# A change to a kernel

A Trainium2 kernel in Tile for eight cores. Each change is traced through the code before it is run; then its result is given, and at the end why.

## The inputs

From the reference program:

~~~python
kernel_name = 'mk_macaron_d1_jaxref_r8_55cd96'
~~~

The reference program's inputs, by name, type and shape, before any split over the cores:

~~~text
L0_attn_x: bfloat16 [8, 512, 128]
L0_attn_w_qkv: bfloat16 [3072, 128]
L0_attn_w_fproj: bfloat16 [64, 32]
L0_attn_b_fproj: bfloat16 [64]
L0_attn_w_out: bfloat16 [128, 1024]
L0_attn_b_out: bfloat16 [128]
L0_ffn_gate_w: bfloat16 [8, 128]
L0_ffn_we_gate: bfloat16 [8, 128, 128]
L0_ffn_we_up: bfloat16 [8, 128, 128]
L0_ffn_we_down: bfloat16 [8, 128, 128]
L0_ffn_ws_gate: bfloat16 [256, 128]
L0_ffn_ws_up: bfloat16 [256, 128]
L0_ffn_ws_down: bfloat16 [128, 256]
~~~

## The kernel

This version passes the check below.

~~~python
import math
from contextlib import ExitStack
import numpy as np
import concourse.bass as bass
import concourse.tile as tile
from concourse import mybir
FP32 = mybir.dt.float32
BF16 = mybir.dt.bfloat16
FP16 = mybir.dt.float16
ACT = mybir.ActivationFunctionType
ALU = mybir.AluOpType
AX = mybir.AxisListType
ENG = mybir.EngineType
T = 4
H = 16
E = 8
CAP = math.ceil(1.25 * 4096 * 2 / 8)
def input_shard_spec():
    eight = ("core_a", "core_b", "hbm")
    return {
        "L0_attn_x": (eight, None, None),
        "L0_attn_w_qkv": (eight, None),
        "L0_attn_w_out": (None, eight),
        "L0_ffn_we_gate": (eight, None, None),
        "L0_ffn_we_up": (eight, None, None),
        "L0_ffn_we_down": (eight, None, None),
    }
def _tables():
    n, d = 512, 64
    freqs = np.float32(10000.0) ** (-np.arange(0, d, 2, dtype=np.float32) / np.float32(d))
    pos = np.arange(n, dtype=np.float32)
    ang = (pos[:, None] * freqs).astype(np.float32)
    sin = np.repeat(np.sin(ang), 2, axis=-1)
    cos = np.repeat(np.cos(ang), 2, axis=-1)
    ff = np.arange(1, 17, dtype=np.float32)
    pf = (pos[:, None] * ff).astype(np.float32)
    four = np.concatenate([np.sin(pf), np.cos(pf)], axis=-1)
    perm = np.array([4 * (j % 128) + j // 128 for j in range(n)])
    cosT = np.tile(cos[perm].T, (2, 1))
    sinT = np.tile(sin[perm].T, (2, 1))
    fourT = np.concatenate([four[perm].T, np.ones((1, n))], axis=0)
    return cosT.astype(np.float16), sinT.astype(np.float16), fourT.astype(np.float16)
def kernel(tc, ins, outs):
    nc = tc.nc
    out = outs[0]
    import ml_dtypes
    x = ins["L0_attn_x"]
    groups = [list(range(8))]
    cosT, sinT, fourT = _tables()
    lt_np = np.zeros((64, 128), np.float16)
    for c in range(8):
        lt_np[8 * c : 8 * c + c] = 1.0
    rope_d = nc.inline_tensor(np.concatenate([cosT, sinT], axis=1), "rope")
    four_d = nc.inline_tensor(fourT, "four")
    lt_d = nc.inline_tensor(lt_np, "ltm")
    pid = nc.sync.partition_id()
    with ExitStack() as st:
        cp = st.enter_context(tc.tile_pool(name="const", bufs=1))
        wp = st.enter_context(tc.tile_pool(name="work", bufs=2))
        ps = st.enter_context(tc.tile_pool(name="ps", bufs=2, space=bass.MemoryType.PSUM))
        st.enter_context(
            tc.manual_schedule(engines={ENG.PE, ENG.Activation, ENG.DVE, ENG.Pool, ENG.SP})
        )
        def bankA(shape, dt=FP32, name="a"):
            return ps.tile(shape, dt, tag="A", name=name)
        def bankB(shape, dt=FP32, name="b"):
            return ps.tile(shape, dt, tag="B", name=name)
        def bankC(shape, dt=FP32, name="c"):
            return ps.tile(shape, dt, tag="C", name=name)
        mm = nc.tensor.matmul
        warm = cp.tile([128, 512], BF16, name="warm")
        nc.vector.memset(warm[:], 0.0)
        xb = cp.tile([128, T, 128], BF16, name="xb")
        nc.sync.dma_start(out=xb[:], in_=x[0, :, :].rearrange("(p t) d -> p t d", t=T))
        nc.scalar.preload_act_table_set("natural_log_exp_and_others")
        id32 = cp.tile([128, 128], FP32, name="id32_sb")
        nc.gpsimd.memset(id32[:], 0.0)
        nc.gpsimd.affine_select(
            out=id32[:], in_=id32[:], compare_op=ALU.not_equal, fill=1.0, base=0, pattern=[[-1, 128]], channel_multiplier=1
        )
        idb = cp.tile([128, 128], BF16, name="idb")
        nc.vector.tensor_copy(idb[:], id32[:])
        ident = idb[:]
        id16 = cp.tile([128, 128], FP16, name="id16")
        nc.vector.tensor_copy(id16[:], id32[:])
        ident16 = id16[:]
        ones16t = cp.tile([128, 128], FP16, name="ones16t")
        nc.vector.memset(ones16t[:], 1.0)
        ones16 = ones16t[:]
        tri = cp.tile([128, 128], FP16, name="tri_sb")
        nc.gpsimd.affine_select(
            out=tri[:], in_=ones16, compare_op=ALU.is_gt, fill=0.0, base=0, pattern=[[1, 128]], channel_multiplier=-1
        )
        tris = tri[:]
        def load_rows(name, n, eng):
            t = cp.tile([128, n, 128], BF16, name="raw_" + name)
            src = ins["L0_ffn_" + name]
            ap = src[:, :] if len(src.shape) == 2 else src[:, :, :].rearrange("e i h -> (e i) h")
            eng.dma_start(out=t[:], in_=ap.rearrange("(p n) h -> p n h", n=n))
            return t
        r_weg = load_rows("we_gate", 1, nc.sync)
        r_weu = load_rows("we_up", 1, nc.sync)
        r_wsg = load_rows("ws_gate", 2, nc.sync)
        r_wsu = load_rows("ws_up", 2, nc.sync)
        gw = cp.tile([8, 128], BF16, name="gw")
        nc.sync.dma_start(out=gw[:], in_=ins["L0_ffn_gate_w"][:, :])
        r_wed = load_rows("we_down", 1, nc.sync)
        r_wo = cp.tile([128, 128], BF16, name="raw_wo")
        nc.sync.dma_start(out=r_wo[:], in_=ins["L0_attn_w_out"][:, :])
        r_qkv = cp.tile([128, 3, 128], BF16, name="raw_qkv")
        nc.sync.dma_start(out=r_qkv[:], in_=ins["L0_attn_w_qkv"][:, :].rearrange("(n p) h -> p n h", p=128))
        r_wsd = cp.tile([128, 256], BF16, name="raw_wsd")
        nc.sync.dma_start(out=r_wsd[:], in_=ins["L0_ffn_ws_down"][:, :])
        ltc = cp.tile([8, 128], FP16, name="ltc")
        nc.sync.dma_start(out=ltc[:], in_=lt_d[bass.ds(pid * 8, 8), :])
        rope = cp.tile([128, 1024], FP16, name="rope_sb")
        nc.sync.dma_start(out=rope[:], in_=rope_d[:, :])
        four = cp.tile([33, 512], FP16, name="four_sb")
        nc.sync.dma_start(out=four[:], in_=four_d[:, :])
        wf = cp.tile([128, 33], BF16, name="wf")
        for k in range(2):
            nc.sync.dma_start(out=wf[k * 64 : (k + 1) * 64, 0:32], in_=ins["L0_attn_w_fproj"][:, :])
            nc.sync.dma_start(out=wf[k * 64 : (k + 1) * 64, 32:33], in_=ins["L0_attn_b_fproj"][:].unsqueeze(1))
        bo = cp.tile([128, 128], BF16, name="bo")
        nc.sync.dma_start(out=bo[:], in_=ins["L0_attn_b_out"][:].unsqueeze(0).to_broadcast([128, 128]))
        V = cp.tile([128, T, H, 65], BF16, name="V")
        nc.gpsimd.memset(V[:, :, :, 64:65], 1.0)
        eps = cp.tile([128, 1], FP32, name="eps")
        nc.gpsimd.memset(eps[:], 1e-5)
        pw = bankA([128, 512], name="pw")
        def pe_warm(n):
            for _ in range(n):
                mm(pw[:], warm[:, 0:128], warm[:], start=True, stop=True)
        def rsqrt(dst, var):
            n = var.shape[-1]
            ve = wp.tile([128, n], FP32, tag="ve%d" % n, bufs=4, name="ve")
            nc.scalar.activation(ve[:], var, ACT.Ln, bias=eps[:])
            nc.scalar.activation(dst, ve[:], ACT.Exp, scale=-0.5)
        class LnRouter:
            def __init__(self, srcs, name):
                self.srcs = srcs
                mv = self.mv = wp.tile([128, T, 2], FP32, tag="mv", name="mv")
                s6 = wp.tile([128, T, 6], FP32, tag="s6r", name="s6r")
                for t in range(T):
                    nc.vector.bn_stats(s6[:, t, :], srcs[t])
                for t in range(T):
                    nc.vector.bn_aggr(mv[:, t, :], s6[:, t, :])
                self.rstd = wp.tile([128, T], FP32, tag="rstd", name="rstd")
                rsqrt(self.rstd[:], mv[:, :, 1])
                self.xn = [wp.tile([128, 128], FP32, tag="xn%d" % t, name="xn") for t in range(T)]
                self.x16 = cp.tile([128, 512], FP16, name="x16_" + name)
                self.xlo = cp.tile([128, 512], FP16, name="xlo_" + name)
                self.pt = {}
            def bias(self):
                self.nb = wp.tile([128, T], FP32, tag="nb", name="nb")
                nc.vector.scalar_tensor_tensor(self.nb[:], self.mv[:, :, 0], -1.0, self.rstd[:], ALU.mult, ALU.mult)
            def norm(self, t, act=False, eng=nc.vector):
                if act:
                    nc.scalar.activation(
                        self.xn[t][:], self.srcs[t], ACT.Identity, scale=self.rstd[:, t : t + 1], bias=self.nb[:, t : t + 1]
                    )
                else:
                    eng.tensor_scalar(
                        self.xn[t][:], self.srcs[t], self.mv[:, t, 0:1], self.rstd[:, t : t + 1], ALU.subtract, ALU.mult
                    )
            def turn(self, k):
                pt = self.pt[k] = bankC([128, 2, 128], name="ptx")
                for j in range(2):
                    nc.tensor.transpose(pt[:, j, :], self.xn[2 * k + j][:], id32[:])
            def high(self, k, act=False):
                sl = slice(k * 256, (k + 1) * 256)
                flat = self.pt[k][:].rearrange("p t d -> p (t d)")
                (nc.scalar.copy if act else nc.vector.tensor_copy)(self.x16[:, sl], flat)
            def low(self, k):
                sl = slice(k * 256, (k + 1) * 256)
                flat = self.pt[k][:].rearrange("p t d -> p (t d)")
                nc.vector.tensor_tensor(self.xlo[:, sl], flat, self.x16[:, sl], ALU.subtract)
        class W:
            pass
        w = W()
        class Router:
            def __init__(self, x16, xlo, name):
                self.name = name
                pl = self.pl = bankC([128, T, 8], name="pl")
                for t in range(T):
                    sl = slice(t * 128, (t + 1) * 128)
                    mm(pl[:, t, :], x16[:, sl], w.gate[:], start=True, stop=False)
                    mm(pl[:, t, :], xlo[:, sl], w.gate[:], start=False, stop=True)
            def choose(self):
                self.choose_a()
                self.choose_b()
            def choose_a(self):
                lg = self.lg = wp.tile([128, T, 8], FP32, tag="lg", name="lg")
                nc.vector.tensor_copy(lg[:], self.pl[:])
                self.mx = mx = wp.tile([128, T, 8], FP32, tag="mx", name="mx")
                for t in range(T):
                    nc.vector.max(mx[:, t, :], lg[:, t, :])
            def choose_b(self):
                lg, mx = self.lg, self.mx
                mask = self.mask = wp.tile([128, T, 8], FP16, tag="mask", name="mask")
                nc.vector.tensor_tensor(mask[:], lg[:], mx[:, :, 1:2].to_broadcast([128, T, 8]), ALU.is_ge)
                pre = self.pre = wp.tile([128, T + 1, 8], FP16, tag="pre", name="pre")
                with nc.allow_low_precision("small integers"):
                    nc.vector.reduce_sum(pre[:, T, :], mask[:].rearrange("p t e -> p e t"), axis=AX.X)
                nc.gpsimd.memset(pre[:, 0, :], 0.0)
            def count(self):
                self.pc = bankC([1, 8], name="pc")
                mm(self.pc[:], ones16[:, 0:1], self.pre[:, T, :], start=True, stop=True)
            def share(self):
                mine = cp.tile([1, 8], FP16, name="mine_" + self.name)
                nc.vector.tensor_copy(mine[:], self.pc[:])
                every = self.every = cp.tile([8, 8], FP16, name="every_" + self.name)
                with tc.collective(replica_groups=groups, shared_outs=[every[:]], sems=1) as cc:
                    (recv,) = cc.sems
                    cc.remote_dma_broadcast_einops(every[:], mine[:], remote_sem=recv, repeat="R p f -> S (R p) f")
                    cc.wait_inc(recv, 16, acquire=[every[:]])
            def prefix(self):
                for t in range(T - 1):
                    nc.gpsimd.tensor_tensor(self.pre[:, t + 1, :], self.pre[:, t, :], self.mask[:, t, :], ALU.add)
            def weights(self):
                s12 = wp.tile([128, T, 1], FP32, tag="s12", name="s12")
                nc.vector.tensor_tensor(s12[:], self.mx[:, :, 0:1], self.mx[:, :, 1:2], ALU.add)
                z = wp.tile([128, T, 8], FP32, tag="z", name="z")
                nc.vector.scalar_tensor_tensor(
                    z[:], self.lg[:], 2.0, s12[:].to_broadcast([128, T, 8]), ALU.mult, ALU.subtract
                )
                th = self.th = wp.tile([128, T, 8], FP32, tag="th", name="th")
                nc.scalar.activation(th[:], z[:], ACT.Tanh, scale=0.5)
            def weights2(self):
                w2 = wp.tile([128, T, 8], FP32, tag="w2", name="w2")
                nc.gpsimd.tensor_scalar(w2[:], self.th[:], 0.5, 0.5, ALU.mult, ALU.add)
                self.comb = wp.tile([128, T, 8], FP32, tag="comb", name="comb")
                nc.gpsimd.tensor_tensor(self.comb[:], w2[:], self.mask[:], ALU.mult)
            def positions(self):
                pp = self.pp = bankC([128, T, 8], name="pp")
                bc = lambda a, n: a.unsqueeze(1).to_broadcast([n, T, 8])
                mm(pp[:], tris, bc(self.pre[:, T, :], 128), start=True, stop=False)
                mm(pp[:], ident16, self.pre[:, 0:T, :], start=False, stop=False)
                mm(pp[:], ltc[:], bc(self.every[:], 8), start=False, stop=True)
                self.ck = wp.tile([128, T, 8], FP32, tag="ck", name="ck")
                nc.vector.scalar_tensor_tensor(self.ck[:], pp[:], float(CAP), self.comb[:], ALU.is_lt, ALU.mult)
        gl = {}
        def glu_mm(j, x16):
            if j < 3 or j % 2 == 0:
                gu = bankA([128, 2, 512], name="gu")
                pg, pu = gu[:, 0, :], gu[:, 1, :]
            else:
                pg, pu = bankB([128, 512], name="pg")[:], bankC([128, 512], name="pu")[:]
            wg = w.sg[:, j, :] if j < 2 else wex[:, j - 2, 0, :]
            wu = w.su[:, j, :] if j < 2 else wex[:, j - 2, 1, :]
            mm(pg, wg, x16[:], start=True, stop=True)
            mm(pu, wu, x16[:], start=True, stop=True)
            gl[j] = (pg, pu)
        def glu_silu(j, pool=False):
            pg, pu = gl[j]
            sg = wp.tile([128, 512], FP16, tag="sg", bufs=4, name="sg")
            nc.scalar.activation(sg[:], pg, ACT.Silu)
            if pool:
                u = wp.tile([128, 512], FP16, tag="u", name="u")
                nc.scalar.copy(u[:], pu)
                pu = u[:]
            gl[j] = (sg, pu)
        def glu_h(j, hs, pool=False):
            sg, pu = gl[j]
            h = wp.tile([128, 512], FP16, tag="h%d" % j, bufs=1, name="h")
            (nc.gpsimd if pool else nc.vector).tensor_tensor(h[:], pu, sg[:], ALU.mult)
            hs[j] = h
        def glu(j, x16, hs, pool=False):
            glu_mm(j, x16)
            glu_silu(j, pool)
            glu_h(j, hs, pool)
        def down_mm(t, hs):
            sl = slice(t * 128, (t + 1) * 128)
            eo = [bankB([128, 4, 128], name="eo"), bankC([128, 4, 128], name="eo")]
            for e in range(8):
                mm(eo[e // 4][:, e % 4, :], hs[2 + e][:, sl], dwo[:, e, 0, :], start=True, stop=True)
            return eo
        def down_scale(t, eo, ck, act):
            sc = [wp.tile([128, 4, 128], FP16, tag="sc%d" % k, name="sc") for k in range(2)]
            for k in range(2):
                if k == 1 and act:
                    for e in range(4):
                        nc.scalar.mul(sc[1][:, e, :], eo[1][:, e, :], ck[:, t, 4 + e : 5 + e])
                else:
                    sl = slice(4 * k, 4 * k + 4)
                    nc.vector.tensor_tensor(
                        sc[k][:], eo[k][:], ck[:, t, sl].unsqueeze(2).to_broadcast([128, 4, 128]), ALU.mult
                    )
            return sc
        def down_shared(t, hs, resid):
            sl = slice(t * 128, (t + 1) * 128)
            py = bankA([128, 128], name="py")
            for j in range(2):
                mm(py[:], hs[j][:, sl], w.sd[:, j, :], start=(j == 0), stop=False)
            if resid is not None:
                mm(py[:], ident, resid, start=False, stop=False)
            return py
        def down_acc(py, sc):
            for e in range(8):
                mm(py[:], ident, sc[e // 4][:, e % 4, :], start=False, stop=(e == 7))
        w.gate = cp.tile([128, 8], BF16, name="T_gate")
        w.sg = cp.tile([128, 2, 128], BF16, name="T_sg")
        w.su = cp.tile([128, 2, 128], BF16, name="T_su")
        w.sd = cp.tile([128, 2, 128], BF16, name="T_sd")
        exmine = cp.tile([128, 2, 128], BF16, name="exmine")
        dwomine = cp.tile([128, 2, 128], BF16, name="dwomine")
        wmine = cp.tile([128, 6, 128], BF16, name="wmine")
        wex = cp.tile([128, 8, 2, 128], BF16, name="wex")
        dwo = cp.tile([128, 8, 2, 128], BF16, name="dwo")
        wall = cp.tile([128, 8, 6, 128], BF16, name="wall")
        def turn(*srcs):
            pt = bankB([128, len(srcs), 128], BF16, name="pt")
            for j, a in enumerate(srcs):
                nc.tensor.transpose(pt[:, j, :], a, ident)
            return pt
        def t_attn():
            pt = turn(*(r_qkv[:, j, :] for j in range(3)))
            nc.vector.tensor_copy(wmine[:, 0:3, :], pt[:])
            rv = wmine[:, 3:6, :].rearrange("p c (h i) -> p c h i", h=2)
            sv = wmine[:, 0:3, :].rearrange("p c (h i two) -> p c h i two", h=2, two=2)
            nc.gpsimd.tensor_scalar(rv[:, :, :, 0:32], sv[:, :, :, :, 1], -1.0, 0.0, ALU.mult, ALU.add)
            nc.gpsimd.tensor_copy(rv[:, :, :, 32:64], sv[:, :, :, :, 0])
        def share(dst, src):
            with tc.collective(replica_groups=groups, shared_outs=[dst[:]], sems=1) as cc:
                (recv,) = cc.sems
                cc.remote_dma_broadcast_einops(
                    dst[:].rearrange("p r c d -> p r (c d)"), src[:].rearrange("p c d -> p (c d)"),
                    remote_sem=recv, repeat="R p f -> S p R f",
                )
                cc.wait_inc(recv, 16, acquire=[dst[:]])
        def block(g):
            return wall[:, g // 3, g % 3, :]
        def rblock(g):
            return wall[:, g // 3, 3 + g % 3, :]
        pe_warm(5)
        pex = turn(r_weg[:, 0, :], r_weu[:, 0, :])
        nc.scalar.copy(exmine[:], pex[:])
        share(wex, exmine)
        pts = turn(r_wsg[:, 0, :], r_wsg[:, 1, :], r_wsu[:, 0, :], r_wsu[:, 1, :])
        l0 = LnRouter([xb[:, t, :] for t in range(T)], "f1")
        nc.scalar.preload_act_table(ACT.Silu)
        pe_warm(2)
        l0.norm(0)
        l0.norm(1)
        l0.norm(3, eng=nc.gpsimd)
        l0.norm(2)
        l0.turn(0)
        pg = bankB([128, 8], BF16, name="pg")
        nc.tensor.transpose(pg[:], gw[:], ident[0:8, 0:8])
        l0.turn(1)
        pe_warm(1)
        nc.vector.tensor_copy(w.sg[:], pts[:, 0:2, :])
        nc.scalar.copy(w.su[:], pts[:, 2:4, :])
        nc.scalar.copy(w.gate[:], pg[:])
        l0.high(0)
        l0.high(1, True)
        l0.low(0)
        l0.low(1)
        pdo = turn(r_wed[:, 0, :], r_wo[:])
        nc.scalar.mul(dwomine[:, 0, :], pdo[:, 0, :], 0.5)
        nc.scalar.copy(dwomine[:, 1, :], pdo[:, 1, :])
        x16, xlo = l0.x16, l0.xlo
        hs = {}
        glu_mm(0, x16)
        glu_silu(0)
        r1 = Router(x16, xlo, "f1")
        glu_mm(1, x16)
        r1.choose_a()
        glu_h(0, hs)
        glu_silu(1)
        r1.choose_b()
        share(dwo, dwomine)
        glu_mm(2, x16)
        r1.count()
        glu_silu(2)
        glu_h(1, hs)
        r1.share()
        glu_mm(3, x16)
        t_attn()
        share(wall, wmine)
        glu_silu(3)
        glu_h(2, hs)
        glu_mm(4, x16)
        glu_silu(4, True)
        glu_h(3, hs)
        glu_h(4, hs, True)
        glu_mm(5, x16)
        glu_silu(5)
        r1.weights()
        glu_h(5, hs)
        r1.prefix()
        r1.weights2()
        glu_mm(6, x16)
        glu_silu(6, True)
        glu_h(6, hs, True)
        psd = turn(*(r_wsd[:].rearrange("p (q j) -> p j q", j=2)[:, j, :] for j in range(2)))
        glu_mm(7, x16)
        glu_silu(7)
        glu_h(7, hs)
        nc.vector.tensor_scalar(w.sd[:], psd[:], 0.5, None, ALU.mult)
        glu_mm(8, x16)
        glu_silu(8)
        glu_h(8, hs)
        r1.positions()
        pf = bankB([33, 128], BF16, name="pf")
        nc.tensor.transpose(pf[:], wf[:], ident)
        wfT = cp.tile([33, 128], BF16, name="wfT")
        nc.scalar.copy(wfT[:], pf[:])
        glu_mm(9, x16)
        glu_silu(9)
        glu_h(9, hs)
        nc.scalar.preload_act_table_set("natural_log_exp_and_others")
        fenc = cp.tile([128, 512], FP16, name="fenc")
        pfe = bankA([128, 512], name="pfe")
        mm(pfe[:], wfT[:], four[:], start=True, stop=True)
        nc.scalar.copy(fenc[:], pfe[:])
        x1 = cp.tile([128, T, 128], FP32, name="x1")
        xa = cp.tile([128, T, 128], FP16, name="xa")
        xaT = cp.tile([128, 512], FP16, name="xaT")
        mv1 = cp.tile([128, T, 2], FP32, name="mv1")
        rstd1 = cp.tile([128, T], FP32, name="rstd1")
        def ln1_a(t, py):
            s6 = wp.tile([128, 6], FP32, tag="s6", bufs=4, name="s6")
            nc.vector.bn_stats(s6[:], py[:])
            nc.vector.bn_aggr(mv1[:, t, :], s6[:])
        def ln1_r(t, n):
            rsqrt(rstd1[:, t : t + n], mv1[:, t : t + n, 1])
        def ln1_x(t, py):
            nc.scalar.copy(x1[:, t, :], py[:])
        def ln1_n(k, src):
            nc.vector.tensor_scalar(
                xa[:, k, :], src, mv1[:, k, 0:1], rstd1[:, k : k + 1], ALU.subtract, ALU.mult
            )
        def ln1_c(t):
            pt = bankB([128, 128], FP16, name="ptn")
            nc.tensor.transpose(pt[:], xa[:, t, :], ident16)
            nc.scalar.copy(xaT[:, t * 128 : (t + 1) * 128], pt[:])
        pvs = {}
        def proj_v(t):
            pv = pvs[t] = bankA([128, 2, 512], name="pv")
            for k in range(2):
                for b in range(4):
                    mm(pv[:, k, b * 128 : (b + 1) * 128], xaT[:, t * 128 : (t + 1) * 128], block(16 + 4 * k + b), start=True, stop=True)
        def copy_v(t):
            nc.scalar.copy(V[:, t, :, 0:64], pvs[t][:].rearrange("p k (h d) -> p (k h) d", d=64))
        ck = r1.ck
        eo0 = down_mm(0, hs)
        eo1 = down_mm(1, hs)
        sc0 = down_scale(0, eo0, ck, False)
        py0 = down_shared(0, hs, xb[:, 0, :])
        down_acc(py0, sc0)
        sc1 = down_scale(1, eo1, ck, True)
        eo2 = down_mm(2, hs)
        py1 = down_shared(1, hs, xb[:, 1, :])
        down_acc(py1, sc1)
        ln1_a(0, py0)
        ln1_x(0, py0)
        sc2 = down_scale(2, eo2, ck, False)
        ln1_a(1, py1)
        ln1_x(1, py1)
        eo3 = down_mm(3, hs)
        py2 = down_shared(2, hs, xb[:, 2, :])
        down_acc(py2, sc2)
        ln1_r(0, 2)
        sc3 = down_scale(3, eo3, ck, True)
        ln1_n(0, x1[:, 0, :])
        ln1_n(1, x1[:, 1, :])
        ln1_a(2, py2)
        ln1_r(2, 1)
        ln1_x(2, py2)
        py3 = down_shared(3, hs, xb[:, 3, :])
        down_acc(py3, sc3)
        ln1_c(0)
        ln1_c(1)
        ln1_n(2, x1[:, 2, :])
        ln1_a(3, py3)
        ln1_r(3, 1)
        ln1_n(3, py3[:])
        proj_v(0)
        ln1_c(2)
        ln1_x(3, py3)
        ln1_c(3)
        attnT = cp.tile([128, 8, 512], FP16, name="attnT")
        recs = cp.tile([128, H, T], FP32, name="recs")
        rot = {}
        def proj_mm(c, which):
            g = c + (8 if which == 0 else 0)
            p1 = bankB([128, 512], name="p1")
            mm(p1[:], block(g), xaT[:], start=True, stop=True)
            p2 = bankB([128, 512], name="p2")
            mm(p2[:], rblock(g), xaT[:], start=True, stop=True)
            return p1, p2
        def rope_mul(p, k):
            t = wp.tile([128, 512], FP16, tag="t%d" % k, bufs=3, name="t")
            nc.vector.tensor_tensor(t[:], p[k][:], rope[:, 512 * k : 512 * k + 512], ALU.mult)
            return t
        def proj(c, which):
            p = proj_mm(c, which)
            return rope_mul(p, 0), rope_mul(p, 1)
        def rope_f(tt, eng):
            t1f = wp.tile([128, 512], FP16, tag="t1f", bufs=3, name="t1f")
            eng.tensor_tensor(t1f[:], tt[0][:], fenc[:], ALU.add)
            return t1f, tt[1]
        def rope_add(c, which, tt, eng):
            r = wp.tile([128, 512], FP16, tag="r%d" % which, bufs=3, name="r")
            eng.tensor_tensor(r[:], tt[0][:], tt[1][:], ALU.add)
            rot[c, which] = r
        Ps = {}
        def scores(c, kt, shift=None):
            S = bankA([128, 2, 512], name="S")
            kr, qr = rot[c, 0], rot[c, 1]
            for h2 in range(2):
                rows = slice(h2 * 64, (h2 + 1) * 64)
                mm(S[:, h2, :], kr[rows, kt * 128 : (kt + 1) * 128], qr[rows, :], start=True, stop=shift is None)
                if shift is not None:
                    mm(S[:, h2, :], shift[0][:], shift[1][:, h2, :], start=False, stop=True)
            if kt == 0:
                Ps[c] = wp.tile([128, T, 2, 512], BF16, tag="P", name="P")
            return S
        def expo(c, kt, S):
            nc.scalar.activation(Ps[c][:, kt, :, :], S[:], ACT.Exp, scale=0.125)
        aos = {}
        pos = {}
        def pv(c, h2, kts=range(T)):
            hh = 2 * c + h2
            if 0 in kts:
                pos[c, h2] = bankC([128, T, 65], name="po")
            po = pos[c, h2]
            for kt in kts:
                for qt in range(T):
                    mm(
                        po[:, qt, :], Ps[c][:, kt, h2, qt * 128 : (qt + 1) * 128], V[:, kt, hh, :],
                        start=(kt == 0 and qt == 0), stop=(kt == T - 1), skip_group_check=True,
                    )
        def recip(c, h2):
            nc.vector.reciprocal(recs[:, 2 * c + h2, :], pos[c, h2][:, :, 64])
        def norm(c, h2):
            if h2 == 0:
                aos[c] = wp.tile([128, T, 128], FP16, tag="ao", name="ao")
            nc.vector.tensor_tensor(
                aos[c][:, :, h2 * 64 : (h2 + 1) * 64], pos[c, h2][:, :, 0:64],
                recs[:, 2 * c + h2, :].unsqueeze(2).to_broadcast([128, T, 64]), ALU.mult,
            )
        backs = {}
        def back_T(c):
            pt = (bankC if c < 6 else bankA)([128, T, 128], FP16, name="pt")
            for t in range(T):
                nc.tensor.transpose(pt[:, t, :], aos[c][:, t, :], ident16)
            backs[c] = pt
        def back_copy(c):
            nc.vector.tensor_copy(attnT[:, c, :], backs[c][:].rearrange("p t d -> p (t d)"))
        pyo = []
        x1b = cp.tile([128, T, 128], FP32, name="x1b")
        def out_init(k):
            pyo.append(bankB([128, 2, 128], name="pyo"))
            for t in range(2):
                mm(pyo[k][:, t, :], id32[:], x1b[:, 2 * k + t, :], start=(t == 0), stop=False, skip_group_check=True)
        def oproj(k, stop=False):
            for t in range(T):
                mm(
                    pyo[t // 2][:, t % 2, :], attnT[:, k, t * 128 : (t + 1) * 128], dwo[:, k, 1, :],
                    start=False, stop=stop, skip_group_check=True,
                )
        def row_max(c):
            kr, qr = rot[c, 0], rot[c, 1]
            nm = wp.tile([128, 2 * T], FP32, tag="nm", name="nm")
            for h2 in range(2):
                rows = slice(h2 * 64, (h2 + 1) * 64)
                for qt in range(T):
                    pm = bankC([128, 512], name="pm")
                    mm(pm[:], qr[rows, qt * 128 : (qt + 1) * 128], kr[rows, :], start=True, stop=True)
                    nc.vector.reduce_max(nm[:, T * h2 + qt : T * h2 + qt + 1], pm[:], axis=AX.X)
            nc.vector.tensor_scalar(nm[:], nm[:], -1.0, None, ALU.mult)
            pr = bankA([1, 2, 512], name="pr")
            for k in range(2 * T):
                nc.tensor.transpose(pr[:, k // T, (k % T) * 128 : (k % T + 1) * 128], nm[:, k : k + 1], id32[:])
            row = wp.tile([1, 2, 512], FP32, tag="nmr", name="nmr")
            nc.vector.tensor_copy(row[:], pr[:])
            return row
        def safe_attention():
            nc.scalar.preload_act_table_set("natural_log_exp_and_others")
            one = wp.tile([1, 128], FP32, tag="one", name="one")
            nc.vector.memset(one[:], 1.0)
            pos.clear()
            pyo.clear()
            for c in range(8):
                for which in range(2):
                    rope_add(c, which, rope_f(proj(c, which), nc.vector), nc.vector)
                row = row_max(c)
                for kt in range(T):
                    expo(c, kt, scores(c, kt, (one, row)))
                for h2 in range(2):
                    pv(c, h2)
                    recip(c, h2)
                    norm(c, h2)
                back_T(c)
                back_copy(c)
            for k in range(2):
                out_init(k)
            for k in range(8):
                oproj(k, k == 7)
        tk = proj(0, 0)
        copy_v(0)
        tk = rope_f(tk, nc.gpsimd)
        proj_v(1)
        copy_v(1)
        tq = proj(0, 1)
        rope_add(0, 0, tk, nc.vector)
        tq = rope_f(tq, nc.vector)
        rope_add(0, 1, tq, nc.vector)
        proj_v(2)
        copy_v(2)
        tk = proj(1, 0)
        proj_v(3)
        copy_v(3)
        S = scores(0, 0)
        tk = rope_f(tk, nc.gpsimd)
        rope_add(1, 0, tk, nc.gpsimd)
        nc.gpsimd.tensor_tensor(x1b[:], x1[:], bo[:].unsqueeze(1).to_broadcast([128, T, 128]), ALU.add)
        for c in range(8):
            expo(c, 0, S)
            S = scores(c, 1)
            expo(c, 1, S)
            if c == 0:
                tq = proj(1, 1)
                tq = rope_f(tq, nc.gpsimd)
            else:
                if c > 1:
                    back_T(c - 2)
                pv(c - 1, 0)
                recip(c - 1, 0)
                if c > 1:
                    back_copy(c - 2)
                norm(c - 1, 0)
            if c == 7:
                oproj(1)
            S = scores(c, 2)
            expo(c, 2, S)
            if c < 6:
                p = proj_mm(c + 2, 0)
                t1 = rope_mul(p, 0)
                if c < 7:
                    rope_add(c + 1, 1, tq, nc.vector)
                tk = (t1, rope_mul(p, 1))
                tk = rope_f(tk, nc.gpsimd)
                rope_add(c + 2, 0, tk, nc.gpsimd)
            elif c < 7:
                rope_add(c + 1, 1, tq, nc.vector)
                out_init(0)
            else:
                oproj(2)
                oproj(3)
            S = scores(c, 3)
            expo(c, 3, S)
            if c > 0:
                pv(c - 1, 1)
                recip(c - 1, 1)
                norm(c - 1, 1)
            if c < 7:
                S = scores(c + 1, 0)
            if c < 6:
                p = proj_mm(c + 2, 1)
                t1 = rope_mul(p, 0)
                tq = (t1, rope_mul(p, 1))
                tq = rope_f(tq, nc.gpsimd)
            elif c < 7:
                out_init(1)
                oproj(0)
            if c == 7:
                oproj(4)
                back_T(6)
                back_copy(6)
                pv(7, 0, (0, 1, 2))
                pv(7, 1, (0, 1, 2))
                oproj(5)
                oproj(6)
        pv(7, 0, (3,))
        recip(7, 0)
        pv(7, 1, (3,))
        recip(7, 1)
        aos[7] = wp.tile([128, T, 128], FP16, tag="ao", name="ao")
        for k in range(2):
            sl = slice(2 * k, 2 * k + 2)
            for h2 in range(2):
                nc.vector.tensor_tensor(
                    aos[7][:, sl, h2 * 64 : (h2 + 1) * 64], pos[7, h2][:, sl, 0:64],
                    recs[:, 14 + h2, sl].unsqueeze(2).to_broadcast([128, 2, 64]), ALU.mult,
                )
            pt = bankA([128, 2, 128], FP16, name="pt")
            for j in range(2):
                nc.tensor.transpose(pt[:, j, :], aos[7][:, 2 * k + j, :], ident16)
            nc.scalar.copy(attnT[:, 7, k * 256 : (k + 1) * 256], pt[:].rearrange("p t d -> p (t d)"))
            for t in range(2 * k, 2 * k + 2):
                mm(
                    pyo[k][:, t % 2, :], attnT[:, 7, t * 128 : (t + 1) * 128], dwo[:, 7, 1, :],
                    start=False, stop=True, skip_group_check=True,
                )
        clip = cp.tile([128, H * T], FP32, name="clip")
        bad = cp.tile([128, H * T], FP32, name="bad")
        badrow = cp.tile([128, 1], FP16, name="badrow")
        badmine = cp.tile([1, 1], FP16, name="badmine")
        badall = cp.tile([8, 1], FP16, name="badall")
        rflat = recs[:].rearrange("p h t -> p (h t)")
        def flag_rows():
            nc.gpsimd.tensor_scalar(clip[:], rflat, 1e-30, 1e30, ALU.max, ALU.min)
            nc.vector.tensor_tensor(bad[:], clip[:], rflat, ALU.not_equal)
            nc.vector.reduce_max(badrow[:], bad[:], axis=AX.X)
            pbad = bankC([1, 1], name="pbad")
            mm(pbad[:], badrow[:], ones16[:, 0:1], start=True, stop=True)
            nc.vector.tensor_copy(badmine[:], pbad[:])
        def flag_share():
            with tc.collective(replica_groups=groups, shared_outs=[badall[:]], sems=1) as cc:
                (recv,) = cc.sems
                cc.remote_dma_broadcast_einops(badall[:], badmine[:], remote_sem=recv, repeat="R p f -> S (R p) f")
                cc.wait_inc(recv, 16, acquire=[badall[:]])
        def ffn2(pyo, first):
            x2 = cp.tile([128, T, 128], FP32, name="x2")
            l2 = LnRouter([pyo[t // 2][:, t % 2, :] for t in range(T)], "f2")
            l2.bias()
            l2.norm(0)
            l2.norm(1)
            l2.norm(2, True)
            l2.norm(3, True)
            nc.scalar.preload_act_table(ACT.Silu)
            l2.turn(0)
            l2.turn(1)
            for k in range(2):
                l2.high(k)
            for k in range(2):
                l2.low(k)
            x16, xlo = l2.x16, l2.xlo
            hs = {}
            glu_mm(0, x16)
            glu_silu(0)
            r2 = Router(x16, xlo, "f2")
            glu_mm(1, x16)
            glu_silu(1)
            r2.choose()
            r2.count()
            glu_h(0, hs)
            r2.share()
            glu_h(1, hs)
            for k in range(2):
                nc.scalar.copy(x2[:, 2 * k : 2 * k + 2, :], pyo[k][:])
            glu(2, x16, hs)
            r2.prefix()
            r2.weights()
            if first:
                flag_rows()
                flag_share()
            glu(3, x16, hs, True)
            r2.weights2()
            glu(4, x16, hs)
            glu(5, x16, hs)
            glu(6, x16, hs, True)
            r2.positions()
            glu(7, x16, hs)
            glu(8, x16, hs)
            glu(9, x16, hs)
            ck = r2.ck
            res = [cp.tile([128, 2, 128], BF16, name="res%d" % k) for k in range(2)]
            gath = [cp.tile([128, 8, 256], BF16, name="gath%d" % k) for k in range(2)]
            def final(t, py):
                nc.vector.tensor_tensor(res[t // 2][:, t % 2, :], py[:], x2[:, t, :], ALU.add)
            def gather(k):
                with tc.collective(replica_groups=groups, shared_outs=[gath[k][:]], sems=1) as cc:
                    (recv,) = cc.sems
                    cc.remote_dma_broadcast_einops(
                        gath[k][:], res[k][:].rearrange("p t d -> p (t d)"), remote_sem=recv, repeat="R p f -> S p R f"
                    )
                    cc.wait_inc(recv, 16, acquire=[gath[k][:]])
                nc.sync.dma_start(
                    out=out[:, :, :].rearrange("r (p t) d -> p r t d", t=T)[:, :, 2 * k : 2 * k + 2, :],
                    in_=gath[k][:].rearrange("p r (t d) -> p r t d", t=2),
                )
            eo0 = down_mm(0, hs)
            eo1 = down_mm(1, hs)
            sc0 = down_scale(0, eo0, ck, False)
            py0 = down_shared(0, hs, None)
            down_acc(py0, sc0)
            sc1 = down_scale(1, eo1, ck, True)
            eo2 = down_mm(2, hs)
            py1 = down_shared(1, hs, None)
            down_acc(py1, sc1)
            final(0, py0)
            sc2 = down_scale(2, eo2, ck, False)
            final(1, py1)
            gather(0)
            eo3 = down_mm(3, hs)
            py2 = down_shared(2, hs, None)
            down_acc(py2, sc2)
            sc3 = down_scale(3, eo3, ck, True)
            final(2, py2)
            py3 = down_shared(3, hs, None)
            down_acc(py3, sc3)
            final(3, py3)
            gather(1)
            return r2
        r2 = ffn2(pyo, True)
        pflag = bankC([1, 1], name="pflag")
        mm(pflag[:], ones16[0:8, 0:1], badall[:], start=True, stop=True)
        flag = cp.tile([1, 1], mybir.dt.int32, name="flag")
        nc.vector.tensor_copy(flag[:], pflag[:])
        fv = nc.values_load(flag[0:1, 0:1], min_val=0, max_val=1 << 20)
        with tc.If(fv > 0):
            safe_attention()
            ffn2(pyo, False)
~~~

## The check

Each version is built for the chip and then run in the instruction-level simulator with its race detector on. The run must end, and the outputs must be finite and agree with the reference within bounds. A version can fail by a data race, a semaphore race, a deadlock, NaN or inf, wrong values, a read of memory that it has not written, or a refusal by the build. The simulator fills memory that was never written with NaN and refuses most reads of bytes that still belong to an earlier tile. Tile gives a tile its slot at its first write; tiles of one tag take their slots in the order in which the code first writes them, while other ready work may be reordered; a deadlock over slots is found when the kernel is built. The race detector takes semaphore waits and drains, with what follows from them, as order. Queue order serves between TensorE's matmuls and transposes, except in the row-tile case below; on another engine it does not order a compute instruction's write after an earlier compute instruction's read, whatever the distance. It also counts as data races, when nothing orders them, two engines on one PSUM bank and 32-partition quadrant, reads included; two matmuls from different row tiles of one tiling mode into one bank and quadrant; and two Pool instructions in which different Q7 cores both read or both write the same 16 partitions, the cores being counted from each operand's start partition. A wait on an engine's compute instruction covers its earlier compute instructions. Most reads of SBUF or PSUM bytes last written under another tensor's name are refused, padding included.

## Change 1, to the kernel above

~~~diff
--- before.py
+++ after.py
@@ -178,6 +178,7 @@
         class W:
             pass
         w = W()
+        w.first_odd = 1
         class Router:
             def __init__(self, x16, xlo, name):
                 self.name = name
@@ -199,13 +200,10 @@
                 lg, mx = self.lg, self.mx
                 mask = self.mask = wp.tile([128, T, 8], FP16, tag="mask", name="mask")
                 nc.vector.tensor_tensor(mask[:], lg[:], mx[:, :, 1:2].to_broadcast([128, T, 8]), ALU.is_ge)
-                pre = self.pre = wp.tile([128, T + 1, 8], FP16, tag="pre", name="pre")
-                with nc.allow_low_precision("small integers"):
-                    nc.vector.reduce_sum(pre[:, T, :], mask[:].rearrange("p t e -> p e t"), axis=AX.X)
-                nc.gpsimd.memset(pre[:, 0, :], 0.0)
             def count(self):
                 self.pc = bankC([1, 8], name="pc")
-                mm(self.pc[:], ones16[:, 0:1], self.pre[:, T, :], start=True, stop=True)
+                for t in range(T):
+                    mm(self.pc[:], ones16[:, 0:1], self.mask[:, t, :], start=(t == 0), stop=(t == T - 1))
             def share(self):
                 mine = cp.tile([1, 8], FP16, name="mine_" + self.name)
                 nc.vector.tensor_copy(mine[:], self.pc[:])
@@ -214,9 +212,6 @@
                     (recv,) = cc.sems
                     cc.remote_dma_broadcast_einops(every[:], mine[:], remote_sem=recv, repeat="R p f -> S (R p) f")
                     cc.wait_inc(recv, 16, acquire=[every[:]])
-            def prefix(self):
-                for t in range(T - 1):
-                    nc.gpsimd.tensor_tensor(self.pre[:, t + 1, :], self.pre[:, t, :], self.mask[:, t, :], ALU.add)
             def weights(self):
                 s12 = wp.tile([128, T, 1], FP32, tag="s12", name="s12")
                 nc.vector.tensor_tensor(s12[:], self.mx[:, :, 0:1], self.mx[:, :, 1:2], ALU.add)
@@ -227,21 +222,26 @@
                 th = self.th = wp.tile([128, T, 8], FP32, tag="th", name="th")
                 nc.scalar.activation(th[:], z[:], ACT.Tanh, scale=0.5)
             def weights2(self):
-                w2 = wp.tile([128, T, 8], FP32, tag="w2", name="w2")
-                nc.gpsimd.tensor_scalar(w2[:], self.th[:], 0.5, 0.5, ALU.mult, ALU.add)
                 self.comb = wp.tile([128, T, 8], FP32, tag="comb", name="comb")
-                nc.gpsimd.tensor_tensor(self.comb[:], w2[:], self.mask[:], ALU.mult)
+                nc.gpsimd.tensor_tensor(self.comb[:], self.th[:], self.mask[:], ALU.mult)
+                nc.gpsimd.tensor_tensor(self.comb[:], self.comb[:], self.mask[:], ALU.add)
             def positions(self):
                 pp = self.pp = bankC([128, T, 8], name="pp")
                 bc = lambda a, n: a.unsqueeze(1).to_broadcast([n, T, 8])
-                mm(pp[:], tris, bc(self.pre[:, T, :], 128), start=True, stop=False)
-                mm(pp[:], ident16, self.pre[:, 0:T, :], start=False, stop=False)
+                for t in range(T):
+                    mm(pp[:], tris, bc(self.mask[:, t, :], 128), start=(t == 0), stop=False)
+                for t in range(T - 1):
+                    k = T - 1 - t
+                    mm(
+                        pp[:, t + 1 :, :], ident16, self.mask[:, t, :].unsqueeze(1).to_broadcast([128, k, 8]),
+                        start=False, stop=False,
+                    )
                 mm(pp[:], ltc[:], bc(self.every[:], 8), start=False, stop=True)
                 self.ck = wp.tile([128, T, 8], FP32, tag="ck", name="ck")
                 nc.vector.scalar_tensor_tensor(self.ck[:], pp[:], float(CAP), self.comb[:], ALU.is_lt, ALU.mult)
         gl = {}
         def glu_mm(j, x16):
-            if j < 3 or j % 2 == 0:
+            if j % 2 == 0 or j < w.first_odd:
                 gu = bankA([128, 2, 512], name="gu")
                 pg, pu = gu[:, 0, :], gu[:, 1, :]
             else:
@@ -357,7 +357,7 @@
         l0.low(0)
         l0.low(1)
         pdo = turn(r_wed[:, 0, :], r_wo[:])
-        nc.scalar.mul(dwomine[:, 0, :], pdo[:, 0, :], 0.5)
+        nc.scalar.mul(dwomine[:, 0, :], pdo[:, 0, :], 0.25)
         nc.scalar.copy(dwomine[:, 1, :], pdo[:, 1, :])
         x16, xlo = l0.x16, l0.xlo
         hs = {}
@@ -366,39 +366,38 @@
         r1 = Router(x16, xlo, "f1")
         glu_mm(1, x16)
         r1.choose_a()
+        glu_mm(2, x16)
         glu_h(0, hs)
         glu_silu(1)
         r1.choose_b()
         share(dwo, dwomine)
-        glu_mm(2, x16)
         r1.count()
         glu_silu(2)
         glu_h(1, hs)
         r1.share()
         glu_mm(3, x16)
+        glu_mm(4, x16)
         t_attn()
-        share(wall, wmine)
         glu_silu(3)
         glu_h(2, hs)
-        glu_mm(4, x16)
+        share(wall, wmine)
         glu_silu(4, True)
+        glu_h(4, hs, True)
         glu_h(3, hs)
-        glu_h(4, hs, True)
         glu_mm(5, x16)
+        glu_mm(6, x16)
         glu_silu(5)
         r1.weights()
         glu_h(5, hs)
-        r1.prefix()
         r1.weights2()
-        glu_mm(6, x16)
         glu_silu(6, True)
         glu_h(6, hs, True)
+        glu_mm(7, x16)
+        glu_mm(8, x16)
+        glu_silu(7)
         psd = turn(*(r_wsd[:].rearrange("p (q j) -> p j q", j=2)[:, j, :] for j in range(2)))
-        glu_mm(7, x16)
-        glu_silu(7)
         glu_h(7, hs)
         nc.vector.tensor_scalar(w.sd[:], psd[:], 0.5, None, ALU.mult)
-        glu_mm(8, x16)
         glu_silu(8)
         glu_h(8, hs)
         r1.positions()
@@ -413,7 +412,6 @@
         fenc = cp.tile([128, 512], FP16, name="fenc")
         pfe = bankA([128, 512], name="pfe")
         mm(pfe[:], wfT[:], four[:], start=True, stop=True)
-        nc.scalar.copy(fenc[:], pfe[:])
         x1 = cp.tile([128, T, 128], FP32, name="x1")
         xa = cp.tile([128, T, 128], FP16, name="xa")
         xaT = cp.tile([128, 512], FP16, name="xaT")
@@ -437,12 +435,24 @@
             nc.scalar.copy(xaT[:, t * 128 : (t + 1) * 128], pt[:])
         pvs = {}
         def proj_v(t):
-            pv = pvs[t] = bankA([128, 2, 512], name="pv")
+            if t < 2:
+                pv = bankA([128, 2, 512], name="pv")
+                pvs[t] = [pv[:, k, :] for k in range(2)]
+            else:
+                pvs[t] = [bankC([128, 512], name="pv")[:] for _ in range(2)]
             for k in range(2):
                 for b in range(4):
-                    mm(pv[:, k, b * 128 : (b + 1) * 128], xaT[:, t * 128 : (t + 1) * 128], block(16 + 4 * k + b), start=True, stop=True)
+                    mm(
+                        pvs[t][k][:, b * 128 : (b + 1) * 128], xaT[:, t * 128 : (t + 1) * 128], block(16 + 4 * k + b),
+                        start=True, stop=True,
+                    )
         def copy_v(t):
-            nc.scalar.copy(V[:, t, :, 0:64], pvs[t][:].rearrange("p k (h d) -> p (k h) d", d=64))
+            for k in range(2):
+                copy_v_half(t, k, False)
+        def copy_v_half(t, k, act):
+            (nc.scalar.copy if act else nc.vector.tensor_copy)(
+                V[:, t, 8 * k : 8 * k + 8, 0:64], pvs[t][k].rearrange("p (h d) -> p h d", d=64)
+            )
         ck = r1.ck
         eo0 = down_mm(0, hs)
         eo1 = down_mm(1, hs)
@@ -450,36 +460,37 @@
         py0 = down_shared(0, hs, xb[:, 0, :])
         down_acc(py0, sc0)
         sc1 = down_scale(1, eo1, ck, True)
+        nc.scalar.copy(fenc[:], pfe[:])
         eo2 = down_mm(2, hs)
         py1 = down_shared(1, hs, xb[:, 1, :])
         down_acc(py1, sc1)
         ln1_a(0, py0)
         ln1_x(0, py0)
-        sc2 = down_scale(2, eo2, ck, False)
+        sc2 = down_scale(2, eo2, ck, True)
         ln1_a(1, py1)
         ln1_x(1, py1)
         eo3 = down_mm(3, hs)
         py2 = down_shared(2, hs, xb[:, 2, :])
         down_acc(py2, sc2)
         ln1_r(0, 2)
-        sc3 = down_scale(3, eo3, ck, True)
+        sc3 = down_scale(3, eo3, ck, False)
         ln1_n(0, x1[:, 0, :])
         ln1_n(1, x1[:, 1, :])
+        py3 = down_shared(3, hs, xb[:, 3, :])
+        down_acc(py3, sc3)
         ln1_a(2, py2)
         ln1_r(2, 1)
         ln1_x(2, py2)
-        py3 = down_shared(3, hs, xb[:, 3, :])
-        down_acc(py3, sc3)
-        ln1_c(0)
-        ln1_c(1)
-        ln1_n(2, x1[:, 2, :])
         ln1_a(3, py3)
         ln1_r(3, 1)
         ln1_n(3, py3[:])
+        ln1_n(2, x1[:, 2, :])
+        ln1_c(0)
+        ln1_c(1)
         proj_v(0)
-        ln1_c(2)
         ln1_x(3, py3)
         ln1_c(3)
+        ln1_c(2)
         attnT = cp.tile([128, 8, 512], FP16, name="attnT")
         recs = cp.tile([128, H, T], FP32, name="recs")
         rot = {}
@@ -599,31 +610,45 @@
                 out_init(k)
             for k in range(8):
                 oproj(k, k == 7)
-        tk = proj(0, 0)
-        copy_v(0)
-        tk = rope_f(tk, nc.gpsimd)
+        wfd = [(wfT, four)]
+        for which in (1, 0):
+            g = 0 if which == 1 else 8
+            bank = bankB if which == 1 else bankC
+            p1, p2 = bank([128, 512], name="p1"), bank([128, 512], name="p2")
+            mm(p2[:], rblock(g), xaT[:], start=True, stop=True)
+            mm(p1[:], block(g), xaT[:], start=True, stop=True)
+            s2 = wp.tile([128, 512], FP16, tag="s2", name="s2")
+            nc.scalar.copy(s2[:], p2[:])
+            t1 = rope_mul((p1, p2), 0)
+            t2 = wp.tile([128, 512], FP16, tag="t1", bufs=3, name="t2")
+            nc.vector.tensor_tensor(t2[:], s2[:], rope[:, 512:1024], ALU.mult)
+            rot[0, which] = (t1, t2)
         proj_v(1)
-        copy_v(1)
-        tq = proj(0, 1)
-        rope_add(0, 0, tk, nc.vector)
-        tq = rope_f(tq, nc.vector)
-        rope_add(0, 1, tq, nc.vector)
-        proj_v(2)
-        copy_v(2)
+        for k in range(2):
+            copy_v_half(0, k, True)
+        for which in (1, 0):
+            t1, t2 = rot[0, which]
+            pr = bankB([128, 512], name="pr")
+            mm(pr[:], wfT[:], four[:], start=True, stop=False)
+            mm(pr[:], ident16, t1[:], start=False, stop=False)
+            mm(pr[:], ident16, t2[:], start=False, stop=True)
+            r = rot[0, which] = wp.tile([128, 512], FP16, tag="r%d" % which, bufs=3, name="r")
+            nc.scalar.copy(r[:], pr[:])
+        for k in range(2):
+            copy_v_half(1, k, True)
+        S = scores(0, 0)
         tk = proj(1, 0)
-        proj_v(3)
-        copy_v(3)
-        S = scores(0, 0)
         tk = rope_f(tk, nc.gpsimd)
         rope_add(1, 0, tk, nc.gpsimd)
-        nc.gpsimd.tensor_tensor(x1b[:], x1[:], bo[:].unsqueeze(1).to_broadcast([128, T, 128]), ALU.add)
         for c in range(8):
             expo(c, 0, S)
             S = scores(c, 1)
             expo(c, 1, S)
             if c == 0:
+                proj_v(2)
                 tq = proj(1, 1)
                 tq = rope_f(tq, nc.gpsimd)
+                copy_v(2)
             else:
                 if c > 1:
                     back_T(c - 2)
@@ -652,6 +677,11 @@
                 oproj(3)
             S = scores(c, 3)
             expo(c, 3, S)
+            if c == 0:
+                proj_v(3)
+                copy_v(3)
+            if c == 1:
+                nc.gpsimd.tensor_tensor(x1b[:], x1[:], bo[:].unsqueeze(1).to_broadcast([128, T, 128]), ALU.add)
             if c > 0:
                 pv(c - 1, 1)
                 recip(c - 1, 1)
@@ -714,6 +744,7 @@
                 cc.remote_dma_broadcast_einops(badall[:], badmine[:], remote_sem=recv, repeat="R p f -> S (R p) f")
                 cc.wait_inc(recv, 16, acquire=[badall[:]])
         def ffn2(pyo, first):
+            w.first_odd = 3
             x2 = cp.tile([128, T, 128], FP32, name="x2")
             l2 = LnRouter([pyo[t // 2][:, t % 2, :] for t in range(T)], "f2")
             l2.bias()
@@ -743,7 +774,6 @@
             for k in range(2):
                 nc.scalar.copy(x2[:, 2 * k : 2 * k + 2, :], pyo[k][:])
             glu(2, x16, hs)
-            r2.prefix()
             r2.weights()
             if first:
                 flag_rows()
~~~

### Trace

1. The hunks, in order.
- `w.first_odd = 1` is a new Python field.
- Tile `pre`, its reduce and its memset go. `count` becomes four accumulating matmuls into `pc` (tag C).
- `prefix` goes.
- `weights2` loses `w2`; `comb` is built by two Pool instructions.
- `positions` uses 4 `tris` matmuls and 3 `ident16` matmuls on `mask`, into `pp` (tag C).
- `glu_mm` chooses banks by `first_odd`.
- `dwomine` half 0 is scaled by 0.25.
- FFN1 issue order changes; `fenc` is copied later.
- `proj_v` uses tag A for t<2 and two tag C banks otherwise; V copies come in halves.
- The down phase swaps which scales use ACT and reorders the LN pieces.
- Head pair 0 gets a new prologue with tag `s2` and PSUM tiles `p1`, `p2`, `pr`.
- `proj_v(2)`, `proj_v(3)` and `x1b` move into the loop.
- `ffn2` sets `first_odd = 3` and drops `prefix`.

2. Counts. `pc` was the ones-column times the sum over t of mask. It is now four matmuls with start at t=0 and stop at t=3, all to the same [1,8] output, so the sum is equal. Every `mask` slice is written by `choose_b` before `count`. No reader of `pre` remains: `count`, `positions` and `prefix` were its only users.

3. Positions. Old: `tris` on the total, plus `pre[t]` = masks 0..t-1, plus the earlier cores' counts. New: t=0..3 add `tris`·mask[t] to all of `pp`, so the first matmul starts the whole [128,4,8] region. Then t=0 adds mask[0] to `pp[:,1:4]` with k=3; t=1 adds mask[1] to `pp[:,2:4]` with k=2; t=2 adds mask[2] to `pp[:,3:4]` with k=1. Slot 3 gets masks 0+1+2 and slot 0 gets none, as required. Shapes match. Does the narrower output miss set bits? The Trainium skill's PSUM page says a matmul without the first flag adds where the bit is set, and the first full-width matmul set all 32 columns. The last `ltc` matmul covers everything with stop. Could the group check object to a narrower member? The printed lines do not show that check. These columns were all opened by the group's start, unlike `pv` and `out_init`, whose later columns were never started and which pass `skip_group_check`. A small risk remains.

4. Weights. `comb` = th·mask + mask = mask·(1+th), twice the old mask·(0.5+0.5·th). `dwo` half 0 goes from 0.5 to 0.25, exact in BF16, so the product is equal. Both FFNs use this `dwo` and this `weights2`. The `dwomine` half 1 copy for attention is unscaled, as before; `w.sd` stays 0.5. The in-place Pool add reads and writes the same partitions on each core and reads its own core's result. Tile orders the dependency. Both operands are SBUF.

5. FFN1 slots, two per tag. B: `pex`, `pts`, `pg`(gate), `pdo`, glu1 pg, glu3 pg, t_attn `pt`, glu5 pg, glu7 pg, `psd`, `pf`, glu9 pg. C: ptx0, ptx1, `pl`, glu1 pu, `pc`, glu3 pu, glu5 pu, glu7 pu, `pp`, glu9 pu. A: `pw`, glu0, glu2, glu4, glu6, glu8, `pfe`.
Is a release ever queued behind an instruction waiting for it? glu1 pu needs ptx1, freed by `low(1)`, earlier on DVE. `pc` needs `pl`, freed in `choose_a`. glu3 pu needs glu1 pu, freed by `glu_h(1)`, before it. glu4 needs glu0, freed by `glu_h(0)`. `pt` needs glu1 pg, freed by `glu_silu(1)`. glu5 pu needs `pc`, freed by the `mine` copy. glu6 needs glu2, freed by `glu_h(2)`. glu7 pu needs glu3 pu, freed by `glu_h(3)`. glu8 needs glu4, freed by the ACT copy to `u`. `psd` needs glu5 pg (`glu_silu(5)`); `pp` needs glu5 pu (`glu_h(5)`). glu9 needs `psd` (the `w.sd` scale) and glu7 pu. All releases are earlier in the code, so no cycle.

6. Moved `glu_h(4, hs, True)` before `glu_h(3)`: Pool against DVE, with separate `h%d` tags and `u` in SBUF. `sg` has four buffers: sg4 reuses sg0, read by `glu_h(0)`. `share(wall, wmine)` follows all `wmine` writes in `t_attn`; its first reader is `proj_v(0)`, much later.

7. Down phase. `pfe` holds one A slot until `nc.scalar.copy(fenc[:], pfe[:])`. py0 takes glu8's slot and py1 needs pfe's. The ACT queue reaches the copy after sc1's four muls, which need only eo1 and `ck`; neither waits on py1. py2 needs py0, freed by `ln1_a(0)` and `ln1_x(0)`. sc2's ACT half stands after `ln1_x(0)` and before py2's accumulation. py3 needs py1, freed by `ln1_x(1)`; sc3 is wholly on DVE before `ln1_a(2)`. The chain closes.

8. LN order. `ln1_n(3, py3[:])` on DVE and `ln1_x(3, py3)` on ACT share a bank, but Tile serialises same-bank engine pairs. `ln1_n(2)` precedes `ln1_c(2)`, and its `x1` source was written by `ln1_x(2)`. `proj_v(0)` needs only xaT[:,0:128], from `ln1_c(0)`.

9. Prologue. which=1: g=0, bank B; which=0: g=8, bank C, matching `proj_mm`. `p1` is created before `p2` but `p2` is written first. Does that upset slots? A slot is taken at first write, so no. B needs the last two `ptn`, freed by ACT copies; C needs eo2 and eo3, freed by sc2 and sc3. t1 = p1·cos; t2 = s2·sin with rope columns 512:1024, both right. `s2` is FP16 of a projection of normalised data: one more rounding, small.
`pr` accumulates wfT·four + t1 + t2, the same as `fenc` + t1 + t2, in FP32. The mixed BF16/FP16 pair is the one that built `pfe`. K=33 then K=128 in one bank: are these different row tiles of one mode? The K=128 matmuls use the full array, another mode, and both start at row 0. `pp` mixes K=128 and K=8 likewise, so queue order serves.
First `pr` takes the B slot freed by the s2 copy, the second the slot freed by t1's multiply. `rot[0, which]` is overwritten with the tile before `scores(0,0)` reads it.

10. V. `proj_v(1)` needs py3's A slot, freed by `ln1_x(3)`. `scores(0,0)` needs pv0, copied on ACT earlier; `scores(0,1)` needs pv1, copied likewise. Inside c=0 `proj_v(2)` takes C slots of which=0's p1 and p2, already consumed; `proj_v(3)` takes those freed by `copy_v(2)`. Half k writes V[:,t,8k:8k+8,0:64] from 512 columns: heads 0..7 then 8..15, as in the old rearrange. The local `pv` in `proj_v` does not rebind the outer function. First reader is `pv(0,0)` in trip c=1, after `copy_v(3)`; column 64 comes from the Pool memset.

11. Tags `t0`, `t1`, bufs 3: generations (0,1), (0,0), (1,0), then (1,1) reuses the first, read by its `pr` matmul earlier. `x1b` at c=1 precedes `out_init(0)` at c=6. `s2` adds 2 KiB while `pre` and `w2` go. `ffn2` with `first_odd = 3` gives j<3 bank A, so `pyo` keeps both B slots until the x2 copies, before `glu(3)`. The loop's last trip is unchanged.

12. Weighing. No fault followed from any step. The riskiest new access is the narrower accumulation `pp[:, t + 1 :, :]`, closed by the full-width `mm(pp[:], tris, ..., start=(t == 0))` before it. The slot chain around the late `fenc` copy is next and closes through ACT order. The forecast is a pass.

Verdict before the run: it passes the check (chance of passing: 85 in 100).

### Result

The version passed the check.

## Why change 1 passed

A near version deadlocked:

~~~text
concourse.bass_interp.DeadlockException: Deadlock detected!
Tile pg_1396 (needed by I-1398, InstMatmult from kernel.py::250) is waiting for a slot of tag 'B' of pool 'ps' (bufs=2); all of that tag's slots are held by pyo_1161, pyo_1191.
If the tiles on a line above must be live at the same time, raise bufs= for their tag or give some of them another tag.
Core 0, ins I-1399, InstMatmult from kernel.py::251 deadlocked waiting for instruction I-1398, InstMatmult from kernel.py::250 to start in instruction I-1399
Core 0, ins I-1401, InstActivation from kernel.py::256 deadlocked waiting for instruction I-1398, InstMatmult from kernel.py::250 to complete in instruction I-1401
[cut]
~~~

From that version to this one:

~~~diff
--- before.py
+++ after.py
@@ -179,4 +179,5 @@
             pass
         w = W()
+        w.first_odd = 1
         class Router:
             def __init__(self, x16, xlo, name):
@@ -241,5 +242,5 @@
         gl = {}
         def glu_mm(j, x16):
-            if j % 2 == 0:
+            if j % 2 == 0 or j < w.first_odd:
                 gu = bankA([128, 2, 512], name="gu")
                 pg, pu = gu[:, 0, :], gu[:, 1, :]
@@ -744,4 +745,5 @@
                 cc.wait_inc(recv, 16, acquire=[badall[:]])
         def ffn2(pyo, first):
+            w.first_odd = 3
             x2 = cp.tile([128, T, 128], FP32, name="x2")
             l2 = LnRouter([pyo[t // 2][:, t % 2, :] for t in range(T)], "f2")
~~~

What decides the case is PSUM slots of tag `B` (`bufs=2`) in `ffn2`. Both are held by the two `pyo` tiles until `nc.scalar.copy(x2[:, 2 * k : 2 * k + 2, :], pyo[k][:])`, which the code issues on ACT after `glu_silu(1)`.

The new `first_odd = 1` lets the first FFN put `glu_mm(1)` in tags B and C, where the B slot is already free. `w.first_odd = 3` at the head of `ffn2` restores `gu = bankA(...)` for j=1, as `j < 3` did before the change. The first odd index that takes B there is then j=3, after the x2 copies.

The near version had only `if j % 2 == 0`, so j=1 in `ffn2` asked for B. Its message says so: `pg_1396` waits for tag `'B'`, "held by pyo_1161, pyo_1191". Counted from the hunk header `@@ -241,5 +242,5 @@`, lines 250 and 251 of the near version are the two matmuls of `glu_mm` and line 256 is the Silu of `glu_silu`. So the I-1401 activation is the Silu of `glu_silu(1)`. It waits for I-1398, and the copies that would free `pyo` stand behind that Silu on ACT's queue. `tc.manual_schedule` lists `ENG.Activation`, so ACT issues in the order of the code and the wait closes on itself.

The near version stopped in a deadlock. The slot rule comes from the message and the check's text, the holding order from the code.

On a chip. No chip run of this version is shown, and a pass in the simulator leaves that open.

The trace in hindsight. The forecast was right. Step 11 decided it: `first_odd = 3` "gives j<3 bank A, so `pyo` keeps both B slots until the x2 copies, before `glu(3)`". Step 12 then ranked the narrower `pp` accumulation and the late `fenc` copy as riskiest and did not name this slot, which the near version's run shows was the tight one. Step 3's open doubt, whether the group check accepts the narrower `pp[:, t + 1 :, :]` members, rested on a check that is not printed; the pass settles it for this version. Step 9's view that K=33 and K=128 matmuls in one bank raise no race is settled for the detector only.

To carry over. When a shared helper's choice of PSUM tag is changed for one caller, recount that tag's held slots at every other caller, and check that each release stands before, not behind, the consumer of the new tile on the same in-order engine queue.
